# A change to a kernel

A Trainium2 kernel in raw Bass for eight cores. Each change is traced through the code before it is run; then its result is given, and at the end why.

## The inputs

From the reference program:

~~~python
kernel_name = 'mk_seq_postln_d1_jaxref_1024_f1c22a'
~~~

The reference program's inputs, by name, type and shape, before any split over the cores:

~~~text
L0_attn_src: float32 [2, 8192, 1024]
L0_attn_ln1_g: float32 [1024]
L0_attn_ln1_b: float32 [1024]
L0_attn_ln2_g: float32 [1024]
L0_attn_ln2_b: float32 [1024]
L0_attn_W1: float32 [1024, 4096]
L0_attn_b1: float32 [4096]
L0_attn_W2: float32 [4096, 1024]
L0_attn_b2: float32 [1024]
L0_ffn_Wg: float32 [8, 1024]
L0_ffn_bg: float32 [8]
L0_ffn_w1: float32 [8, 2048, 1024]
L0_ffn_w2: float32 [8, 1024, 1024]
~~~

## The kernel

This version passes the check below. Parts that the changes do not touch are left out, as marked.

~~~python
import numpy as np
import ml_dtypes
import concourse.bass as bass
import concourse.mybir as mybir
from concourse.bass_utils import run_bass_kernel_spmd
F32 = mybir.dt.float32
BF16 = mybir.dt.bfloat16
I32 = mybir.dt.int32
U32 = mybir.dt.uint32
AF = mybir.ActivationFunctionType
ALU = mybir.AluOpType
AX = mybir.AxisListType
NCORES = 8
T = 2048
HALO = 256
TH = T + 2 * HALO
D = 1024
DC = 8
H = 16
S = 8192
DFF = 4096
NHC = DFF // 128
NT = T // 128
NKT = TH // 128
NB = NT // 2
E = 8
MDFF = 2048
LN_EPS = 1e-5
CAP = 640
CT = CAP // 128
CH = CAP // 2
NSLOT = E * CAP
ROW = 1088
BIG = 4096.0
W_CT = 512
W_F = 520
W_S = 528
W_T = 536
PRE = (0, 1, 2, 4, 6)
NOS = 5
SBUF_BASE = 16512
SBUF_END = 229376 - 64
class Ctr:
    def __init__(self, nc, name):
        self.h = nc.alloc_semaphore(name)
        self.n = 0
    def inc(self, instr, k=1):
        instr.then_inc(self.h, k)
        self.n += k
        return (self.h, self.n)
    def now(self):
        return (self.h, self.n)
class Bump:
    def __init__(self, lo, hi):
        self.at, self.hi = lo, hi
    def take(self, nbytes):
        o = (self.at + 31) // 32 * 32
        self.at = o + nbytes
        assert self.at <= self.hi, (self.at, self.hi)
        return o
class Builder:
    def __init__(self):
        nc = self.nc = bass.Bass("TRN2", target_bir_lowering=False)
        assert nc.sbuf_base <= SBUF_BASE, nc.sbuf_base
        self.te, self.ve, self.se, self.sy, self.ge = nc.tensor, nc.vector, nc.scalar, nc.sync, nc.gpsimd
# ... lines 66 to 74 left out
        self.moe_entry()
    def wait(self, eng, *toks):
        for tok in toks:
            if tok is None:
                continue
            h, n = tok
            key = (eng.engine, id(h))
            if self.seen.get(key, 0) >= n:
                continue
            self.seen[key] = n
            eng.wait_ge(h, n)
    def dram(self):
        nc = self.nc
        def ext(name, shape, dt=F32):
            return nc.dram_tensor(name, shape, dt, kind="ExternalInput").ap()
        self.d_srcTB = ext("srcTB", [NKT, 128, DC, 128])
        self.d_srcP = ext("srcP", [TH, D])
        self.d_w1 = ext("w1", [D, DFF])
        self.d_w2 = ext("w2", [DFF, D])
# ... lines 94 to 104 left out
        self.d_out = nc.dram_tensor("out", [T, D], F32, kind="ExternalOutput").ap()
        self.d_y = nc.dram_tensor("y_d", [T, D], F32, kind="Internal").ap()
        self.d_acc = nc.dram_tensor("acc_d", [T, D], F32, kind="Internal").ap()
        self.d_pw1 = nc.dram_tensor("pw1_d", [len(PRE), 128, DC, MDFF], BF16, kind="Internal").ap()
        self.d_pw2 = nc.dram_tensor("pw2_d", [len(PRE), 128, DC, D], BF16, kind="Internal").ap()
        self.d_xg = nc.dram_tensor("xg_d", [NSLOT, ROW // 2], I32, kind="Internal").ap()
    def sbuf(self):
        nc = self.nc
        def at(name, shape, dt, off):
            return nc.alloc_sbuf_tensor_at(name, shape, dt, offset=off).ap()
        cb = Bump(SBUF_BASE, SBUF_BASE + 4352)
        def con(name, shape, dt):
            n = int(np.prod(shape[1:])) * (2 if dt == BF16 else 4)
            return at(name, shape, dt, cb.take(n))
        self.IDENT = con("ident_s", [128, 128], BF16)
# ... lines 120 to 127 left out
        self.VONES = con("vones_s", [128, NKT], BF16)
# ... lines 129 to 142 left out
        self.RD = [con(f"rd{k}_s", [128, 6], F32) for k in range(2)]
# ... lines 144 to 163 left out
        RO = W2O + 65536
        self.W1 = at("w1_s", [128, DC, DFF], BF16, W1O)
        self.W2 = at("w2_s", [128, NHC, D], BF16, W2O)
        nb = Bump(RO, SBUF_END)
# ... lines 168 to 173 left out
        RA = nb.at
        a = Bump(RA, SBUF_END)
        self.SRCB = at("srcb", [128, 7, DC, 128], BF16, a.take(7 * 2048))
        self.VTOK = at("vtok", [128, 7, H, 65], BF16, a.take(7 * 2080))
        self.SF = at("sf", [128, 6, D], F32, a.take(6 * 4096))
        x = Bump(W2O + 49152, W2O + 65536)
        self.ES = at("es", [128, 4, 1280], BF16, x.take(4 * 2560))
        self.TMP = at("tmpa", [128, 2, 384], F32, x.take(2 * 1536))
# ... lines 182 to 220 left out
        self.PS = nc.alloc_psum_tensor("ps", [128, 8, 512], F32).ap()
        self.PSB = self.PS.bitcast(BF16)
    def sems(self):
        nc = self.nc
        self.sT, self.sV, self.sS, self.sP = (Ctr(nc, "s_" + x) for x in "tvsp")
        self.cC = Ctr(nc, "c_const")
        self.cI = Ctr(nc, "c_ident")
        self.cKa, self.cKb = Ctr(nc, "c_ka"), Ctr(nc, "c_kb")
        self.cFa, self.cFb = Ctr(nc, "c_fa"), Ctr(nc, "c_fb")
        self.cB2 = Ctr(nc, "c_b2")
        self.cPW = [Ctr(nc, f"c_pw{k}") for k in range(len(PRE))]
        self.cSF = [Ctr(nc, f"c_sf{k}") for k in range(6)]
        self.cK = [Ctr(nc, f"c_k{k}") for k in range(7)]
        self.cYS = [Ctr(nc, f"c_ys{k}") for k in range(3)]
        self.cW1 = Ctr(nc, "c_w1")
        self.cW2 = Ctr(nc, "c_w2")
# ... lines 237 to 251 left out
    def preload_set(self, name):
        from concourse.hw_specs import get_activation_tables
        names = list(get_activation_tables(self.nc.m.arch).keys())
        self.se.add_instruction(mybir.InstLoadActFuncSet(
            name=self.nc.get_next_instruction_name(), act_func_set_id=names.index(name),
            ins=[], outs=[]))
    def stats(self, k, src):
        ve, sV = self.ve, self.sV
        ve.bn_stats(self.ST[k][:, 0:6], src[:, 0:512])
        self.wait(ve, sV.inc(ve.bn_stats(self.ST[k][:, 6:12], src[:, 512:1024])))
        self.wait(ve, sV.inc(ve.bn_aggr(self.MV[k], self.ST[k])))
        return sV.inc(ve.tensor_scalar_add(self.VE[k], self.MV[k][:, 1:2], LN_EPS))
    def rstd(self, k, v_ve):
        self.wait(self.ge, v_ve)
        return self.sP.inc(self.ge.tensor_tensor(self.RS[k], self.VE[k], self.MH, ALU.pow))
    def load_key(self, kt, *free):
        ge = self.ge
        self.wait(ge, *free)
        self.k_tok[kt] = self.cK[kt % 7].inc(ge.dma_start(out=self.SRCB[:, kt % 7], in_=self.d_srcTB[kt]), 16)
    def load_sf(self, kt, *free):
        sy = self.sy
        self.wait(sy, *free)
        self.sf_tok[kt] = self.cSF[kt % 6].inc(
            sy.dma_start(out=self.SF[:, (kt + 4) % 6], in_=self.d_srcP[128 * kt:128 * kt + 128, :]), 16)
    def build_v(self, kt, *free):
        ge, sl = self.ge, kt % 7
        self.wait(ge, *free)
        self.wait(ge, self.sf_tok[kt], self.v_const)
        ge.tensor_copy(self.VTOK[:, sl, :, 64:65], self.VONES[:, kt:kt + 1].unsqueeze(1).broadcast_to([128, H, 1]))
        self.vt_tok[kt] = self.sP.inc(ge.tensor_copy(
            self.VTOK[:, sl, :, 0:64], self.SF[:, (kt + 4) % 6].rearrange("p (h d) -> p h d", h=H)))
    def load_w(self, i):
        if i < 8:
            r = self.d_w1.rearrange("(c p) n -> p c n", p=128)
            self.w1_tok = self.cW1.inc(self.ge.dma_start(out=self.W1[:, i, :], in_=r[:, i, :]), 16)
        else:
            j = 4 * (i - 8)
            r = self.d_w2.rearrange("(c p) n -> p c n", p=128)
            self.w2_tok = self.cW2.inc(self.ge.dma_start(out=self.W2[:, j:j + 4, :], in_=r[:, j:j + 4, :]), 16)
    def prologue(self):
        te, ve, se, sy, ge = self.te, self.ve, self.se, self.sy, self.ge
        self.k_tok, self.sf_tok, self.vt_tok = {}, {}, {}
        for c, hp in ((self.cKa, 0), (self.cKb, 4)):
            tok = c.inc(ge.dma_start(out=self.SRCB[:, 0:5, hp:hp + 4, :],
                                     in_=self.d_srcTB[0:5, :, hp:hp + 4, :].rearrange("k p c n -> p k c n")), 16)
            if hp == 0:
                self.ka_tok = tok
        for kt in range(5):
            self.k_tok[kt] = self.cKb.now()
        v_ident = self.cI.inc(sy.dma_start(out=self.IDENT, in_=self.d_ident), 16)
        self.cC.inc(sy.dma_start(out=self.VONES, in_=self.d_vones), 16)
        self.v_const = self.cC.inc(sy.dma_start(out=self.TRI, in_=self.d_tri), 16)
        rows = self.d_srcP[0:640, :].rearrange("(k p) n -> p k n", p=128)
        for c, lo in ((self.cFa, 0), (self.cFb, 512)):
            c.inc(sy.dma_start(out=self.SF[:, 4:6, lo:lo + 512], in_=rows[:, 0:2, lo:lo + 512]), 16)
            c.inc(sy.dma_start(out=self.SF[:, 0:3, lo:lo + 512], in_=rows[:, 2:5, lo:lo + 512]), 16)
        for kt in range(5):
            self.sf_tok[kt] = self.cFb.now()
        self.load_sf(5)
        self.wait(ge, self.v_const)
        for kt in range(5):
            ge.tensor_copy(self.VTOK[:, kt, :, 64:65], self.VONES[:, kt:kt + 1].unsqueeze(1).broadcast_to([128, H, 1]))
        for half, c in ((0, self.cFa), (1, self.cFb)):
            self.wait(ge, c.now())
            for kt in range(5):
                tok = self.sP.inc(ge.tensor_copy(
                    self.VTOK[:, kt, 8 * half:8 * half + 8, 0:64],
                    self.SF[:, (kt + 4) % 6, 512 * half:512 * half + 512].rearrange("p (h d) -> p h d", h=8)))
                if half == 0:
                    self.va_tok = tok
                else:
                    self.vt_tok[kt] = tok
            if half == 0:
                self.load_key(5)
        self.load_key(6)
        for kt in (6, 7):
            self.load_sf(kt, self.vt_tok[kt - 6])
        ve.memset(self.ONESF, 1.0)
        ve.memset(self.ONESB, 1.0)
        ve.memset(self.MH, -0.5)
        ve.memzero(self.CZ)
        ve.memset(self.CO, 1.0)
        self.wait(ve, v_ident)
        v_id = self.sV.inc(ve.tensor_copy(self.IDENTF, self.IDENT))
        self.preload_set("exp_and_others")
        self.wait(te, self.ka_tok)
        t = self.sT.inc(te.matmul(self.PS[:, 0, :], self.SRCB[0:64, 2, 0, :], self.SRCB[0:64, 0:4, 0, :],
                                  start=True, stop=True))
        self.wait(ve, t)
        v = self.sV.inc(ve.tensor_reduce(self.MROW, self.PS[:, 0, :], AX.X, ALU.max))
        self.wait(te, v, v_id)
        t = self.sT.inc(te.matmul(self.PS[0:1, 1, 0:128], self.MROW, self.IDENTF, is_transpose=True,
                                  start=True, stop=True))
        self.wait(ve, t)
        v = self.sV.inc(ve.tensor_reduce(self.MROW[0:1, :], self.PS[0:1, 1, 0:128], AX.X, ALU.max))
        self.wait(te, v)
        t = self.sT.inc(te.matmul(self.PS[:, 1, 0:1], self.ONESF, self.MROW[0:1, :], start=True, stop=True))
        self.wait(ve, t)
        self.v_negm = self.sV.inc(ve.tensor_scalar(self.NEGM, self.PS[:, 1, 0:1], -1.0, 24.0, ALU.mult, ALU.add))
    def attention(self):
        te, ve, se, sy, ge = self.te, self.ve, self.se, self.sy, self.ge
        sT, sV, sS = self.sT, self.sV, self.sS
        PS, ES = self.PS, self.ES
        NU = NT * 8
        t_qk, t_pv, s_ex, v_mk, v_ev = {}, {}, {}, {}, {}
        self.wait(se, self.v_negm)
        self.wait(ve, self.v_const)
        self.wait(te, self.v_negm)
        tri = self.TRI.unsqueeze(1).broadcast_to([128, 2, 2, 128])
        def qk(n):
            i, hp = divmod(n, 8)
            b0 = 3 * (n % 2)
            if i > 0 or hp == 4:
                self.wait(te, *(self.k_tok[i + j] for j in range(5)))
            if n >= 2:
                self.wait(te, s_ex[n - 2])
            mm = t_e4 = None
            for j, hf in ((4, 0), (1, 1), (0, 0), (2, 1), (1, 0), (3, 1), (2, 0), (4, 1), (3, 0), (0, 1)):
                col = 896 * hf + 128 * j
                if (j, hf) == (0, 1):
                    self.wait(te, t_e4)
                mm = te.matmul(PS[:, b0 + col // 512, col % 512:col % 512 + 128],
                               self.SRCB[64 * hf:64 * hf + 64, (i + j) % 7, hp, :],
                               self.SRCB[64 * hf:64 * hf + 64, (i + 2) % 7, hp, :],
                               start=True, stop=True)
                if t_e4 is None:
                    t_e4 = sT.inc(mm)
            t_qk[n] = sT.inc(mm)
        def ex(n):
            b0 = 3 * (n % 2)
            self.wait(se, t_qk[n])
            if n >= 4:
                self.wait(se, t_pv[n - 4])
            src = bass.AP(PS.tensor, PS.offset + 512 * b0, [[4096, 128], [896, 2], [1, 640]])
            s_ex[n] = sS.inc(se.activation(ES[:, n % 4, :].rearrange("p (h k) -> p h k", h=2), src, AF.Exp,
                                           bias=self.NEGM))
        def mask(n):
            self.wait(ve, s_ex[n])
            e = bass.AP(ES.tensor, ES.offset + (n % 4) * 1280, [[5120, 128], [640, 2], [512, 2], [1, 128]])
            v_mk[n] = sV.inc(ve.tensor_mul(e, e, tri))
        def group(n):
            i, hp = divmod(n, 8)
            return 3 * i + hp // 3
        def pv(n):
            i, hp = divmod(n, 8)
            g = group(n)
            bank = 6 + g % 2
            if i == 0 and hp == 0:
                self.wait(te, self.va_tok)
            if i > 0 or hp == 4:
                self.wait(te, *(self.vt_tok[i + j] for j in range(5)))
            if hp % 3 == 0 and g >= 2:
                self.wait(te, v_ev[g - 2])
            self.wait(te, v_mk[n])
            mm = None
            for hf in range(2):
                c0 = 65 * (2 * (hp % 3) + hf)
                for j in range(5):
                    mm = te.matmul(PS[:, bank, c0:c0 + 65],
                                   ES[:, n % 4, 640 * hf + 128 * j:640 * hf + 128 * j + 128],
                                   self.VTOK[:, (i + j) % 7, 2 * hp + hf, :],
                                   start=(j == 0), stop=(j == 4))
            t_pv[n] = sT.inc(mm)
        def load_consts():
            for out, in_ in ((self.SUT, self.d_sut), (self.B1T, self.d_b1T), (self.MISC, self.d_misc),
                             (self.WG, self.d_wgT.rearrange("(c p) e -> p c e", p=128)),
                             (self.BG, self.d_bg.broadcast_to([128, E]))):
                self.c2_tok = self.cG1.inc(sy.dma_start(out=out, in_=in_), 16)
            self.cG1.inc(sy.dma_start(out=self.G1, in_=self.d_rows[0:1, :].broadcast_to([128, D])), 16)
            self.g1_tok = self.cG1.inc(sy.dma_start(out=self.B1, in_=self.d_rows[1:2, :].broadcast_to([128, D])), 16)
        def evict(n):
            i, hp = divmod(n, 8)
            if hp not in (2, 5, 7):
                return
            g = group(n)
            bank, k = 6 + g % 2, g % 2
            h0 = 6 * (hp // 3)
            nh = 6 if hp != 7 else 4
            p = PS[:, bank, 0:65 * nh].rearrange("p (h c) -> p h c", c=65)
            self.wait(ve, t_pv[n])
            self.wait(ve, sV.inc(ve.reciprocal(self.RD[k][:, 0:nh], p[:, :, 64])))
            tmp = self.TMP[:, k, 0:64 * nh].rearrange("p (h c) -> p h c", c=64)
            v_ev[g] = sV.inc(ve.tensor_mul(tmp, p[:, :, 0:64],
                                           self.RD[k][:, 0:nh].unsqueeze(2).broadcast_to([128, nh, 64])))
            self.wait(ve, v_ev[g], self.sf_tok[i + 2], self.vt_tok[i + 2])
            y = self.SF[:, i % 6, 64 * h0:64 * (h0 + nh)]
            v = sV.inc(ve.tensor_add(y, y, self.TMP[:, k, 0:64 * nh]))
            if hp == 7:
                self.wait(sy, v)
                self.ys_tok[i] = self.cYS[i % 3].inc(
                    sy.dma_start(out=self.d_y[128 * i:128 * i + 128, :], in_=self.SF[:, i % 6]), 16)
                if i == 0:
                    load_consts()
                if i >= 1 and i + 7 < NKT:
                    self.load_sf(i + 7, self.ys_tok[i - 1])
                if i in (3, 4):
                    self.load_u(i - 3)
# ... lines 449 to 451 left out
        for n in range(NU + 4):
            if n < NU:
                qk(n)
                ex(n)
            if 0 <= n - 1 < NU:
                mask(n - 1)
            if 0 <= n - 2 < NU:
                pv(n - 2)
            if 0 <= n - 4 < NU:
                evict(n - 4)
            if n % 8 == 3 and n < NU:
                i = n // 8
                if i + 5 < NKT:
                    self.build_v(i + 5, t_pv[8 * (i - 1) - 1] if i >= 2 else None)
                if i >= 1 and i + 6 < NKT:
                    self.load_key(i + 6, t_qk[8 * i - 1])
                if i < 12:
                    self.load_w(i)
                elif i >= 14:
# ... lines 471 to 481 left out
            if n == NU:
                self.wait(te, s_ex[NU - 2])
                for t in (0, 1):
                    self.prep_ut(t, self.vt_tok[NKT - 1], bank=2 - t)
        self.t_attn = t_pv[NU - 1]
        self.s_attn = s_ex[NU - 1]
        self.v_attn = sV.now()
    def load_u(self, t, *free):
        sy = self.sy
        self.wait(sy, self.ys_tok[t], *free)
        self.u_tok[t] = self.cU[t % 4].inc(sy.dma_start(out=self.U[t % 4], in_=self.d_y[128 * t:128 * t + 128, :]), 16)
    def load_sb(self, t, *free):
        sy = self.sy
        self.wait(sy, *free)
        self.sbl_tok[t] = self.cSB[t % 2].inc(
            sy.dma_start(out=self.SB[t % 2], in_=self.d_srcP[HALO + 128 * t:HALO + 128 * t + 128, :]), 16)
    def add_sb(self, t):
        ve = self.ve
        self.wait(ve, self.sbl_tok[t], self.g2_tok)
        self.v_sba[t] = self.sV.inc(ve.tensor_add(self.SB[t % 2], self.SB[t % 2], self.B2L))
    def prep_stats(self, t):
        self.wait(self.ve, self.u_tok[t])
        k = t % 2
        self.p_r1[t] = self.rstd(k, self.stats(k, self.U[t % 4]))
    def prep_affine(self, t):
        ve, se, ge, sV = self.ve, self.se, self.ge, self.sV
        k, u = t % 2, self.U[t % 4]
        self.wait(ve, self.g1_tok)
        self.wait(ve, sV.inc(ve.scalar_tensor_tensor(u, u, self.MV[k][:, 0:1], self.G1, ALU.subtract, ALU.mult)))
        self.wait(ve, self.p_r1[t])
        self.v_u[t] = sV.inc(ve.scalar_tensor_tensor(u, u, self.RS[k], self.B1, ALU.mult, ALU.add))
    def prep_cast(self, t):
        se = self.se
        self.wait(se, self.v_u[t], self.t_ut.get(t - 1), self.vt_tok[NKT - 1])
        self.s_ub[t] = self.sS.inc(se.copy(self.UBF1 if t == 1 else self.UBF, self.U[t % 4]))
    def transpose8(self, src, *toks, bank=3):
        te = self.te
        self.wait(te, *toks)
        if bank == 3:
            self.wait(te, self.x_bank3)
        mm = None
        for dc in range(DC):
            mm = te.matmul(self.PSB[:, bank, 128 * dc:128 * dc + 128], src[:, 128 * dc:128 * dc + 128], self.IDENT,
                           is_transpose=True, start=True, stop=True)
        return self.sT.inc(mm)
    def prep_ut(self, t, *free, bank=3):
        se = self.se
        self.t_ut[t] = self.transpose8(self.UBF1 if t == 1 else self.UBF, self.s_ub[t], bank=bank)
        self.wait(se, self.t_ut[t], *free)
        c = 128 * (t % 2)
        self.s_ut[t] = self.sS.inc(
            se.copy(self.UT[:, :, c:c + 128], self.PSB[:, bank, :].rearrange("p (c n) -> p c n", c=DC)))
        if bank == 3:
            self.x_bank3 = self.s_ut[t]
    def post(self, t):
        ve, se, sy, sV = self.ve, self.se, self.sy, self.sV
        k, u = 2 + t % 2, self.U[t % 4]
        b = 4 + 2 * (t % 2)
        self.wait(ve, self.t_f2[t], self.s_ub[t])
        self.v_f2[t] = sV.inc(ve.tensor_add(u, u, self.PS[:, b:b + 2, :].rearrange("p b n -> p (b n)")))
        self.wait(ve, self.v_f2[t])
        p = self.rstd(k, self.stats(k, u))
        self.wait(ve, sV.inc(ve.scalar_tensor_tensor(u, u, self.MV[k][:, 0:1], self.G2, ALU.subtract, ALU.mult)))
        self.wait(ve, p, self.v_sba[t])
        self.v_sb[t] = sV.inc(ve.scalar_tensor_tensor(u, u, self.RS[k], self.SB[t % 2], ALU.mult, ALU.add))
        self.wait(ve, self.v_sb[t])
        p = self.rstd(k, self.stats(k, u))
        self.wait(ve, p)
        self.v_x1[t] = sV.inc(ve.tensor_scalar(u, u, self.MV[k][:, 0:1], self.RS[k], ALU.subtract, ALU.mult))
        self.wait(sy, self.v_x1[t])
        self.ac_tok[t] = self.cAC[t % 4].inc(sy.dma_start(out=self.d_acc[128 * t:128 * t + 128, :], in_=u), 16)
        if t + 2 < NT:
            self.load_sb(t + 2, self.v_sb[t])
    def hi_cast(self, t):
        se = self.se
        self.wait(se, self.v_x1[t], self.sc_tok.get(t - 2), self.xi_tok if t % 2 else None)
        self.s_hi[t] = self.sS.inc(se.copy(self.HI[t % 2][:, 0:D], self.U[t % 4]))
    def low(self, t):
        ve = self.ve
        self.wait(ve, self.s_hi[t], self.t_lo.get(t - 1))
        self.v_lo[t] = self.sV.inc(ve.tensor_sub(self.LO, self.U[t % 4], self.HI[t % 2][:, 0:D]))
    def gate_hi(self, t):
        se = self.se
        tok = self.transpose8(self.HI[t % 2], self.s_hi[t])
        self.wait(se, tok, self.t_glo.get(t - 1))
        self.x_bank3 = self.s_ht[t] = self.sS.inc(
            se.copy(self.HT, self.PSB[:, 3, :].rearrange("p (c n) -> p c n", c=DC)))
    def gate_lo(self, t):
        te, se = self.te, self.se
        self.wait(te, self.s_ht[t], self.v_cum.get(t - 1))
        mm = None
        for dc in range(DC):
            mm = te.matmul(self.PS[:, 2, 0:16], self.HT[:, dc, :], self.WGC[:, dc, :], start=(dc == 0), stop=False)
        t_h = self.sT.inc(mm)
        self.t_lo[t] = tok = self.transpose8(self.LO, self.v_lo[t])
        self.wait(se, tok, t_h)
        self.x_bank3 = self.s_lt[t] = self.sS.inc(
            se.copy(self.HT, self.PSB[:, 3, :].rearrange("p (c n) -> p c n", c=DC)))
    def gate_mm(self, t):
        te, ve, se, sV = self.te, self.ve, self.se, self.sV
        g, PS = self.G, self.PS
        self.wait(te, self.s_lt[t])
        mm = None
        for dc in range(DC):
            mm = te.matmul(PS[:, 2, 0:8], self.HT[:, dc, :], self.WGC[:, dc, 0:8], start=False, stop=(dc == DC - 1))
        self.t_glo[t] = self.sT.inc(mm)
        w = lambda ins: self.wait(ve, sV.inc(ins))
        iota = self.MISC[:, 0:16].rearrange("p (a e) -> p a e", a=2)
        self.wait(ve, self.t_glo[t])
        w(ve.tensor_add(g["l1"], PS[:, 2, 8:16], self.BG))
        w(ve.tensor_add(g["lg"], PS[:, 2, 0:8], g["l1"]))
        w(ve.max(g["srt"], g["lg"]))
        sV.inc(ve.tensor_sub(g["df"], g["srt"][:, 1:2], g["srt"][:, 0:1]))
        v_df = sV.now()
        self.wait(se, v_df)
        s_ex = self.sS.inc(se.activation(g["ex"], g["df"], AF.Exp))
        w(ve.max_index(g["ix"], g["srt"], g["lg"]))
        w(ve.tensor_copy(g["ixf"], g["ix"][:, 0:2]))
        w(ve.tensor_tensor(g["oh"], iota, g["ixf"].unsqueeze(2).broadcast_to([128, 2, E]), ALU.is_equal))
        v_ind = sV.inc(ve.tensor_add(g["ind"], g["oh"][:, 0, :], g["oh"][:, 1, :]))
        sV.inc(ve.tensor_tensor(g["mm"][:, 0:1], g["ixf"][:, 0:1], g["ixf"][:, 1:2], ALU.min))
        w(ve.tensor_tensor(g["mm"][:, 1:2], g["ixf"][:, 0:1], g["ixf"][:, 1:2], ALU.max))
        w(ve.tensor_tensor(g["ohm"], iota, g["mm"].unsqueeze(2).broadcast_to([128, 2, E]), ALU.is_equal))
        hii = self.HII[t % 2]
        hif = hii.bitcast(F32)
        self.wait(ve, self.sc_tok.get(t - 2), self.xi_tok if t % 2 else self.v_hi0)
        sV.inc(ve.tensor_scalar(hii[:, W_F:W_F + 16].rearrange("p (a e) -> p a e", a=2), g["ohm"],
                                self.MISC[:, 32 + t:33 + t], BIG, ALU.mult, ALU.add))
        sV.inc(ve.tensor_scalar(hii[:, W_T:W_T + 1], self.MISC[:, 32 + t:33 + t], BIG, None, ALU.add))
        self.wait(ve, s_ex)
        w(ve.tensor_scalar_add(g["df"], g["ex"], 1.0))
        w(ve.reciprocal(g["w"][:, 0:1], g["df"]))
        w(ve.tensor_mul(g["w"][:, 1:2], g["ex"], g["w"][:, 0:1]))
        w(ve.tensor_mul(g["ow"], g["oh"], g["w"].unsqueeze(2).broadcast_to([128, 2, E])))
        w(ve.tensor_add(self.CTALL[:, t, :], g["ow"][:, 0, :], g["ow"][:, 1, :]))
        sV.inc(ve.tensor_copy(hif[:, W_CT:W_CT + 8], self.CTALL[:, t, :]))
        self.v_ind[t] = v_ind
    def gate_cnt(self, t):
        te, ve, ge, sV = self.te, self.ve, self.ge, self.sV
        g, PS = self.G, self.PS
# ... lines 622 to 628 left out
        w(ve.tensor_add(g["sl"], PS[:, 2, 16:24], self.BASEC))
# ... lines 630 to 638 left out
    def ffn(self):
        te, ve, se, sy, ge = self.te, self.ve, self.se, self.sy, self.ge
        sT, sV, sS = self.sT, self.sV, self.sS
# ... lines 642 to 653 left out
        self.cB2.inc(sy.dma_start(out=self.B2F, in_=self.d_rows[4:5, :].broadcast_to([3, D])), 16)
# ... lines 655 to 668 left out
        lo = self.LO[0:3, :]
        self.wait(ve, self.cB2.now())
        for k in range(3):
            self.wait(ve, sV.inc(ve.tensor_copy(lo, self.B2F)))
# ... lines 673 to 680 left out
        def clear_lists():
            self.wait(se, v_in)
            self.xi_tok = self.cXI.inc(se.dma_start(
                out=self.d_xg.rearrange("(t p) c -> p t c", p=128),
                in_=self.HII[1].unsqueeze(1).broadcast_to([128, NSLOT // 128, ROW // 2])), 16)
# ... lines 686 to 688 left out
        precast = self.precast_list()
        s_h = {}
        for b in range(NB):
# ... lines 692 to 696 left out
            for hc in range(NHC):
# ... lines 698 to 707 left out
                s_h[n] = sS.inc(se.activation(self.HQ[:, hc, :], self.PS[:, bank, 0:256], AF.Relu,
                                              bias=self.B1T[:, hc:hc + 1]))
                self.t_f1end = t1
                if b == 0 and hc == 20:
                    clear_lists()
                if b > 0:
                    if hc == 0:
# ... lines 715 to 734 left out
                    if hc == 28:
                        self.add_sb(ta)
                        self.add_sb(tb)
                    if hc == 4 and precast:
                        precast.pop(0)()
                if more and hc == 15:
                    if b > 0:
                        self.load_u(na, self.ac_tok[pa], self.s_hi[pa], self.v_lo[pa])
                        self.load_u(nb, self.ac_tok[pb], self.s_hi[pb], self.v_lo[pb])
                if more and hc == 22:
                    self.prep_stats(na)
                    self.prep_affine(na)
                if more and hc == 26:
                    self.prep_stats(nb)
                    self.prep_affine(nb)
            self.wait(te, self.w2_tok, v_b2, self.v_attn)
            if not more:
                self.early_expert_loads()
            for k, t in enumerate((ta, tb)):
# ... lines 754 to 761 left out
                for hc in range(NHC):
# ... lines 763 to 770 left out
                    if more and k == 0:
                        if hc == 2:
                            self.prep_cast(na)
                        if hc == 8:
                            self.prep_ut(na, self.t_f1end)
                        if hc == 16:
                            self.prep_cast(nb)
                        if hc == 22:
                            self.prep_ut(nb)
                    if k == 1:
                        if hc == 4 and precast:
                            precast.pop(0)()
                        if hc == 22:
                            self.hi_cast(ta)
                            self.low(ta)
                        if not more and hc == 25:
                            self.gate_hi(ta)
                        if not more and hc == 28:
                            self.gate_lo(ta)
                self.t_f2[t] = sT.inc(mm)
        while precast:
            precast.pop(0)()
        ta, tb = NT - 2, NT - 1
        self.post(tb)
        self.gate_mm(ta)
# ... lines 796 to 803 left out
    def early_expert_loads(self):
        self.e1_tok, self.e2_tok = {}, {}
        self.load_w1e(0, self.t_f1end)
    def precast_list(self):
        ge = self.ge
        def part(x, w, lo, hi):
            def go():
                src, dst = ((self.d_mw1, self.d_pw1), (self.d_mw2, self.d_pw2))[w]
                self.pw_tok[x] = self.cPW[x].inc(ge.dma_start(
                    out=dst[x][:, lo:hi, :],
                    in_=src[PRE[x]].rearrange("(c p) n -> p c n", p=128)[:, lo:hi, :]), 16)
            return go
# ... lines 816 to 820 left out
    def moe_entry(self):
        nc = self.nc
        te, ve, se, sy, ge = self.te, self.ve, self.se, self.sy, self.ge
        sV = self.sV
        g = self.G
        self.preload_set("silu_and_others")
        self.wait(ve, sV.now())
        self.wait(ve, sV.inc(ve.tensor_sub(g["sl"], self.BASEC, self.MISC[:, 24:32])))
        self.wait(ve, sV.inc(ve.tensor_reduce(g["df"], g["sl"], AX.X, ALU.max)))
        v_fl = sV.inc(ve.tensor_scalar(self.FLAG, g["df"], float(CAP), None, ALU.is_gt))
        for eng in (te, ve, se, sy, ge):
            self.wait(eng, v_fl)
        over = nc.values_load(self.FLAG[0:1, 0:1], min_val=0, max_val=1, skip_runtime_bounds_check_because="written as 0 or 1 by is_gt")
        with nc.If(over > 0):
# ... lines 835 to 837 left out
        with nc.Else():
            self.sparse()
    def load_w1e(self, e, *free):
        if e in PRE:
            self.wait(self.sy, self.pw_tok[PRE.index(e)], *free)
            self.e1_tok[e] = self.cE1[e % 2].inc(
                self.sy.dma_start(out=self.W1E[e % 2], in_=self.d_pw1[PRE.index(e)]), 16)
            return []
        def part(c):
            def go():
                self.wait(self.ge, *free)
                self.e1_tok[e] = self.cD1[e % 2].inc(self.ge.dma_start(
                    out=self.W1E[e % 2][:, c:c + 2, :],
                    in_=self.d_mw1[e].rearrange("(c p) n -> p c n", p=128)[:, c:c + 2, :]), 16)
            return go
        return [part(c) for c in (0, 2, 4, 6)]
    def load_w2e(self, e, *free):
        if e in PRE:
            self.wait(self.sy, self.pw_tok[PRE.index(e)], *free)
            self.e2_tok[e] = self.cE2[e % 2].inc(
                self.sy.dma_start(out=self.W2E[e % 2], in_=self.d_pw2[PRE.index(e)]), 16)
            return
        self.wait(self.ge, *free)
        self.e2_tok[e] = self.cD2[e % 2].inc(self.ge.dma_start(
            out=self.W2E[e % 2], in_=self.d_mw2[e].rearrange("(c p) n -> p c n", p=128)), 16)
    def sparse(self):
        te, ve, se, sy, ge = self.te, self.ve, self.se, self.sy, self.ge
        sT, sV, sS, sP = self.sT, self.sV, self.sS, self.sP
        PS, PSB = self.PS, self.PSB
        xg_tok, ga_tok, gs_tok, os_tok = {}, {}, {}, {}
        t_xt, s_xt, t_w1, t_w2, v_y, v_o = {}, {}, {}, {}, {}, {}
        end_b = (self.t_f2end, self.v_cum[NT - 1], self.s_lt[NT - 1], self.sc_tok[NT - 1], self.sc_tok[NT - 2],
                 *(self.ac_tok[t] for t in range(NT - 4, NT)))
        def load_xg(e, *free):
            self.wait(sy, *free)
            xg_tok[e] = self.cXG[e % 2].inc(sy.dma_start(
                out=self.XGI[e % 2],
                in_=self.d_xg[CAP * e:CAP * e + CAP, :].rearrange("(t p) c -> p t c", p=128)), 16)
# ... lines 876 to 998 left out
                    def finish(gi=gi, sl=sl, q=q, p_r=p_r, k=k, t=t, e=e):
                        o = gi % NOS
                        self.wait(ve, p_r, os_tok.get(gi - NOS))
                        v_o[gi] = sV.inc(ve.tensor_scalar(self.OS[o], self.GA[sl], self.MV[q][:, 0:1], self.RS[q],
                                                          ALU.subtract, ALU.mult))
                        self.wait(ge, v_o[gi])
                        os_tok[gi] = self.cOS[o].inc(ge.indirect_dma_start(
                            out=self.d_out, out_offset=bass.IndirectOffsetOnAxis(ap=self.XGI[k][:, t, W_S + e:W_S + e + 1], axis=0),
                            in_=self.OS[o], in_offset=None, bounds_check=self.r_tok, oob_is_err=False), 16)
# ... lines 1008 to 1021 left out
        for c in self.cGS:
            self.wait(ge, c.now())
    def dense(self):
        nc = self.nc
        te, ve, se, sy, ge = self.te, self.ve, self.se, self.sy, self.ge
        fT, fV, fS, fP = (Ctr(nc, "f_" + x) for x in "tvsp")
        fD, fO = Ctr(nc, "f_d"), Ctr(nc, "f_o")
        PS, PSB = self.PS, self.PSB
# ... lines 1030 to 1032 left out
        for eng in (te, ve, se, sy, ge):
            self.wait(eng, *end_b)
        self.wait(ge, *self.e1_tok.values(), *self.e2_tok.values())
        W1E, W2E = self.W1E[0], self.W2E[0]
        o_tok = t_end = v_end = None
        for c in range(4):
            rows = self.d_acc[512 * c:512 * c + 512, :].rearrange("(t p) n -> p t n", p=128)
            self.wait(ge, t_end, v_end, o_tok)
            fD.inc(ge.dma_start(out=self.FX, in_=rows), 16)
            self.wait(ge, fD.now())
            d_x = fD.inc(ge.dma_start(out=self.FY, in_=rows), 16)
            self.wait(te, d_x)
            for t in range(4):
                if t:
                    self.wait(te, fS.now())
                mm = None
                for dc in range(DC):
# ... lines 1050 to 1052 left out
                fS.inc(se.copy(self.FXT[:, :, 128 * t:128 * t + 128],
                               PSB[:, 0, :].rearrange("p (c n) -> p c n", c=DC)))
            self.wait(te, fS.now())
            for e in range(E):
                self.wait(ge, t_end, v_end, d_x)
                fD.inc(ge.dma_start(out=W1E, in_=self.d_mw1[e].rearrange("(c p) n -> p c n", p=128)), 16)
                self.wait(ge, fD.now())
                d_w = fD.inc(ge.dma_start(out=W2E, in_=self.d_mw2[e].rearrange("(c p) n -> p c n", p=128)), 16)
                self.wait(te, d_w, v_end)
                for j in range(DC):
                    if j:
                        self.wait(te, fV.now())
                    mm = None
                    for x in range(2):
# ... lines 1067 to 1071 left out
                    if j:
                        self.wait(se, fV.now())
                    s = fS.inc(se.activation(self.FSG, PS[:, 0, :], AF.Silu))
                    self.wait(ve, s, tt)
                    fV.inc(ve.tensor_mul(self.FA[:, j, :], self.FSG, PS[:, 1, :]))
                self.wait(te, fV.now())
                for t in range(4):
                    if t:
                        self.wait(te, fV.now())
                    mm = None
                    for hf in range(2):
# ... lines 1083 to 1104 left out
_NC_CACHE = {}
def get_nc():
    if "nc" not in _NC_CACHE:
        _NC_CACHE["nc"] = Builder().nc
    return _NC_CACHE["nc"]
def make_inputs(core, X):
    bf = ml_dtypes.bfloat16
    b, t0 = core // 4, 2048 * (core % 4)
    src = np.asarray(X["L0_attn_src"][b], np.float32)
    pad = np.zeros((TH, D), np.float32)
    lo, hi = max(0, t0 - HALO), min(S, t0 + T + HALO)
    pad[lo - (t0 - HALO):hi - (t0 - HALO)] = src[lo:hi]
    srcTB = np.ascontiguousarray(pad.reshape(NKT, 128, DC, 128).transpose(0, 3, 2, 1))
    inside = (np.arange(TH) + t0 - HALO >= 0) & (np.arange(TH) + t0 - HALO < S)
    vones = inside.reshape(NKT, 128).T.astype(np.float32).astype(bf)
    k = np.arange(128)[:, None]
# ... lines 1121 to 1123 left out
    misc[:, 0:16] = np.tile(np.arange(8), 2)[None, :]
    misc[0:3, 16:19] = np.eye(3)
    misc[:, 24:32] = (np.arange(8) * CAP)[None, :]
    misc[:, 32:48] = np.arange(16)[None, :] * 128 + np.arange(128)[:, None] - BIG
    f = lambda n: np.asarray(X[n], np.float32)
    return {
        "srcTB": srcTB,
        "srcP": pad,
        "w1": np.ascontiguousarray(f("L0_attn_W1")),
        "w2": np.ascontiguousarray(f("L0_attn_W2")),
# ... lines 1134 to 1146 left out
def kernel(**inputs):
    nc = get_nc()
    in_maps = [make_inputs(c, inputs) for c in range(NCORES)]
    res = run_bass_kernel_spmd(nc, in_maps, core_ids=list(range(NCORES)))
    out = np.empty((2, S, D), np.float32)
    for c in range(NCORES):
        b, t0 = c // 4, 2048 * (c % 4)
        out[b, t0:t0 + T] = np.asarray(res.results[c]["out"])
    return out
~~~

## The check

Each version is built for the chip and then run in the instruction-level simulator with its race detector on. The run must end, and the outputs must be finite and agree with the reference within bounds. A version can fail by a data race, a semaphore race, a deadlock, NaN or inf, wrong values, a read of memory that it has not written, or a refusal by the build. The simulator fills memory that was never written with NaN and refuses most reads of bytes that still belong to an earlier tile.

## Change 1, to the kernel above

~~~diff
--- before.py
+++ after.py
@@ -36,7 +36,7 @@
 W_F = 520
 W_S = 528
 W_T = 536
-PRE = (0, 1, 2, 4, 6)
+PRE = (0, 1, 3, 5)
 NOS = 5
 SBUF_BASE = 16512
 SBUF_END = 229376 - 64
@@ -87,7 +87,6 @@
         nc = self.nc
         def ext(name, shape, dt=F32):
             return nc.dram_tensor(name, shape, dt, kind="ExternalInput").ap()
-        self.d_srcTB = ext("srcTB", [NKT, 128, DC, 128])
         self.d_srcP = ext("srcP", [TH, D])
         self.d_w1 = ext("w1", [D, DFF])
         self.d_w2 = ext("w2", [DFF, D])
@@ -174,7 +173,7 @@
         RA = nb.at
         a = Bump(RA, SBUF_END)
         self.SRCB = at("srcb", [128, 7, DC, 128], BF16, a.take(7 * 2048))
-        self.VTOK = at("vtok", [128, 7, H, 65], BF16, a.take(7 * 2080))
+        self.VTOK = at("vtok", [128, 7, 8, 130], BF16, a.take(7 * 2080))
         self.SF = at("sf", [128, 6, D], F32, a.take(6 * 4096))
         x = Bump(W2O + 49152, W2O + 65536)
         self.ES = at("es", [128, 4, 1280], BF16, x.take(4 * 2560))
@@ -225,12 +224,10 @@
         self.sT, self.sV, self.sS, self.sP = (Ctr(nc, "s_" + x) for x in "tvsp")
         self.cC = Ctr(nc, "c_const")
         self.cI = Ctr(nc, "c_ident")
-        self.cKa, self.cKb = Ctr(nc, "c_ka"), Ctr(nc, "c_kb")
         self.cFa, self.cFb = Ctr(nc, "c_fa"), Ctr(nc, "c_fb")
         self.cB2 = Ctr(nc, "c_b2")
         self.cPW = [Ctr(nc, f"c_pw{k}") for k in range(len(PRE))]
         self.cSF = [Ctr(nc, f"c_sf{k}") for k in range(6)]
-        self.cK = [Ctr(nc, f"c_k{k}") for k in range(7)]
         self.cYS = [Ctr(nc, f"c_ys{k}") for k in range(3)]
         self.cW1 = Ctr(nc, "c_w1")
         self.cW2 = Ctr(nc, "c_w2")
@@ -264,10 +261,18 @@
     def rstd(self, k, v_ve):
         self.wait(self.ge, v_ve)
         return self.sP.inc(self.ge.tensor_tensor(self.RS[k], self.VE[k], self.MH, ALU.pow))
-    def load_key(self, kt, *free):
-        ge = self.ge
-        self.wait(ge, *free)
-        self.k_tok[kt] = self.cK[kt % 7].inc(ge.dma_start(out=self.SRCB[:, kt % 7], in_=self.d_srcTB[kt]), 16)
+    def key_blocks(self, kt, hp, n, bank, col):
+        mm = None
+        for j in range(n):
+            mm = self.te.matmul(self.PSB[:, bank, col + 128 * j:col + 128 * j + 128],
+                                self.VTOK[:, kt % 7, hp + j, 1:129], self.IDENT,
+                                is_transpose=True, start=True, stop=True)
+        return self.sT.inc(mm)
+    def key_copy(self, eng, ctr, kt, hp, n, bank, col, *toks):
+        self.wait(eng, *toks)
+        dst = self.SRCB[:, kt % 7, hp:hp + n, :]
+        src = self.PSB[:, bank, col:col + 128 * n].rearrange("p (c k) -> p c k", c=n)
+        return ctr.inc(eng.tensor_copy(dst, src) if eng is self.ve else eng.copy(dst, src))
     def load_sf(self, kt, *free):
         sy = self.sy
         self.wait(sy, *free)
@@ -277,9 +282,9 @@
         ge, sl = self.ge, kt % 7
         self.wait(ge, *free)
         self.wait(ge, self.sf_tok[kt], self.v_const)
-        ge.tensor_copy(self.VTOK[:, sl, :, 64:65], self.VONES[:, kt:kt + 1].unsqueeze(1).broadcast_to([128, H, 1]))
+        ge.tensor_copy(self.VTOK[:, sl, :, 0:130:129], self.VONES[:, kt:kt + 1].unsqueeze(1).broadcast_to([128, 8, 2]))
         self.vt_tok[kt] = self.sP.inc(ge.tensor_copy(
-            self.VTOK[:, sl, :, 0:64], self.SF[:, (kt + 4) % 6].rearrange("p (h d) -> p h d", h=H)))
+            self.VTOK[:, sl, :, 1:129], self.SF[:, (kt + 4) % 6].rearrange("p (c n) -> p c n", c=8)))
     def load_w(self, i):
         if i < 8:
             r = self.d_w1.rearrange("(c p) n -> p c n", p=128)
@@ -291,13 +296,6 @@
     def prologue(self):
         te, ve, se, sy, ge = self.te, self.ve, self.se, self.sy, self.ge
         self.k_tok, self.sf_tok, self.vt_tok = {}, {}, {}
-        for c, hp in ((self.cKa, 0), (self.cKb, 4)):
-            tok = c.inc(ge.dma_start(out=self.SRCB[:, 0:5, hp:hp + 4, :],
-                                     in_=self.d_srcTB[0:5, :, hp:hp + 4, :].rearrange("k p c n -> p k c n")), 16)
-            if hp == 0:
-                self.ka_tok = tok
-        for kt in range(5):
-            self.k_tok[kt] = self.cKb.now()
         v_ident = self.cI.inc(sy.dma_start(out=self.IDENT, in_=self.d_ident), 16)
         self.cC.inc(sy.dma_start(out=self.VONES, in_=self.d_vones), 16)
         self.v_const = self.cC.inc(sy.dma_start(out=self.TRI, in_=self.d_tri), 16)
@@ -310,20 +308,17 @@
         self.load_sf(5)
         self.wait(ge, self.v_const)
         for kt in range(5):
-            ge.tensor_copy(self.VTOK[:, kt, :, 64:65], self.VONES[:, kt:kt + 1].unsqueeze(1).broadcast_to([128, H, 1]))
+            ge.tensor_copy(self.VTOK[:, kt, :, 0:130:129], self.VONES[:, kt:kt + 1].unsqueeze(1).broadcast_to([128, 8, 2]))
         for half, c in ((0, self.cFa), (1, self.cFb)):
             self.wait(ge, c.now())
             for kt in range(5):
                 tok = self.sP.inc(ge.tensor_copy(
-                    self.VTOK[:, kt, 8 * half:8 * half + 8, 0:64],
-                    self.SF[:, (kt + 4) % 6, 512 * half:512 * half + 512].rearrange("p (h d) -> p h d", h=8)))
-                if half == 0:
-                    self.va_tok = tok
-                else:
+                    self.VTOK[:, kt, 4 * half:4 * half + 4, 1:129],
+                    self.SF[:, (kt + 4) % 6, 512 * half:512 * half + 512].rearrange("p (c n) -> p c n", c=4)))
+                if half:
                     self.vt_tok[kt] = tok
             if half == 0:
-                self.load_key(5)
-        self.load_key(6)
+                self.va_tok = tok
         for kt in (6, 7):
             self.load_sf(kt, self.vt_tok[kt - 6])
         ve.memset(self.ONESF, 1.0)
@@ -334,7 +329,11 @@
         self.wait(ve, v_ident)
         v_id = self.sV.inc(ve.tensor_copy(self.IDENTF, self.IDENT))
         self.preload_set("exp_and_others")
-        self.wait(te, self.ka_tok)
+        self.wait(te, self.va_tok, v_ident)
+        t_k = [self.key_blocks(kt, 0, 4, kt, 0) for kt in range(5)]
+        self.k_half = [self.key_copy(*((ve, self.sV) if kt % 2 else (se, self.sS)), kt, 0, 4, kt, 0, t_k[kt])
+                       for kt in range(5)]
+        self.wait(te, *self.k_half)
         t = self.sT.inc(te.matmul(self.PS[:, 0, :], self.SRCB[0:64, 2, 0, :], self.SRCB[0:64, 0:4, 0, :],
                                   start=True, stop=True))
         self.wait(ve, t)
@@ -353,7 +352,7 @@
         sT, sV, sS = self.sT, self.sV, self.sS
         PS, ES = self.PS, self.ES
         NU = NT * 8
-        t_qk, t_pv, s_ex, v_mk, v_ev = {}, {}, {}, {}, {}
+        t_qk, t_pv, s_ex, v_mk, v_ev, t_kb, v_kc = {}, {}, {}, {}, {}, {}, {}
         self.wait(se, self.v_negm)
         self.wait(ve, self.v_const)
         self.wait(te, self.v_negm)
@@ -364,7 +363,11 @@
             if i > 0 or hp == 4:
                 self.wait(te, *(self.k_tok[i + j] for j in range(5)))
             if n >= 2:
-                self.wait(te, s_ex[n - 2])
+                self.wait(te, s_ex[n - 2], v_kc.get(n - 2))
+            kt = i + 5
+            if kt < NKT and 3 <= hp < 7:
+                self.wait(te, self.vt_tok[kt])
+                t_kb[n] = self.key_blocks(kt, 2 * (hp - 3), 2, b0 + 1, 256)
             mm = t_e4 = None
             for j, hf in ((4, 0), (1, 1), (0, 0), (2, 1), (1, 0), (3, 1), (2, 0), (4, 1), (3, 0), (0, 1)):
                 col = 896 * hf + 128 * j
@@ -385,6 +388,20 @@
             src = bass.AP(PS.tensor, PS.offset + 512 * b0, [[4096, 128], [896, 2], [1, 640]])
             s_ex[n] = sS.inc(se.activation(ES[:, n % 4, :].rearrange("p (h k) -> p h k", h=2), src, AF.Exp,
                                            bias=self.NEGM))
+        def second_halves():
+            free = None
+            self.wait(te, self.vt_tok[4])
+            for kt in range(5):
+                eng, ctr = (ve, sV) if kt % 2 else (se, sS)
+                if kt >= 2:
+                    self.wait(te, self.k_tok[kt - 2])
+                t = self.key_blocks(kt, 4, 4, 7, 512 * (kt % 2))
+                self.k_tok[kt] = self.key_copy(eng, ctr, kt, 4, 4, 7, 512 * (kt % 2), t)
+        def key_part(n):
+            if n in t_kb:
+                i, hp = divmod(n, 8)
+                v_kc[n] = self.key_copy(ve, sV, i + 5, 2 * (hp - 3), 2, 3 * (n % 2) + 1, 256, t_kb[n], s_ex[n])
+                self.k_tok[i + 5] = v_kc[n]
         def mask(n):
             self.wait(ve, s_ex[n])
             e = bass.AP(ES.tensor, ES.offset + (n % 4) * 1280, [[5120, 128], [640, 2], [512, 2], [1, 128]])
@@ -402,14 +419,16 @@
                 self.wait(te, *(self.vt_tok[i + j] for j in range(5)))
             if hp % 3 == 0 and g >= 2:
                 self.wait(te, v_ev[g - 2])
+            if g == 1:
+                self.wait(te, self.k_tok[3], self.k_tok[4])
             self.wait(te, v_mk[n])
             mm = None
             for hf in range(2):
-                c0 = 65 * (2 * (hp % 3) + hf)
+                c0 = 130 * (hp % 3) + 65 * hf
                 for j in range(5):
                     mm = te.matmul(PS[:, bank, c0:c0 + 65],
                                    ES[:, n % 4, 640 * hf + 128 * j:640 * hf + 128 * j + 128],
-                                   self.VTOK[:, (i + j) % 7, 2 * hp + hf, :],
+                                   self.VTOK[:, (i + j) % 7, hp, 65 * hf:65 * hf + 65],
                                    start=(j == 0), stop=(j == 4))
             t_pv[n] = sT.inc(mm)
         def load_consts():
@@ -427,12 +446,14 @@
             bank, k = 6 + g % 2, g % 2
             h0 = 6 * (hp // 3)
             nh = 6 if hp != 7 else 4
-            p = PS[:, bank, 0:65 * nh].rearrange("p (h c) -> p h c", c=65)
+            base, pairs = PS.offset + 512 * bank, nh // 2
+            sums = bass.AP(PS.tensor, base, [[4096, 128], [130, pairs], [129, 2]])
+            vals = bass.AP(PS.tensor, base + 1, [[4096, 128], [130, pairs], [64, 2], [1, 64]])
+            rd = self.RD[k][:, 0:nh].rearrange("p (c h) -> p c h", h=2)
             self.wait(ve, t_pv[n])
-            self.wait(ve, sV.inc(ve.reciprocal(self.RD[k][:, 0:nh], p[:, :, 64])))
-            tmp = self.TMP[:, k, 0:64 * nh].rearrange("p (h c) -> p h c", c=64)
-            v_ev[g] = sV.inc(ve.tensor_mul(tmp, p[:, :, 0:64],
-                                           self.RD[k][:, 0:nh].unsqueeze(2).broadcast_to([128, nh, 64])))
+            self.wait(ve, sV.inc(ve.reciprocal(rd, sums)))
+            tmp = self.TMP[:, k, 0:64 * nh].rearrange("p (c h d) -> p c h d", h=2, d=64)
+            v_ev[g] = sV.inc(ve.tensor_mul(tmp, vals, rd.unsqueeze(3).broadcast_to([128, pairs, 2, 64])))
             self.wait(ve, v_ev[g], self.sf_tok[i + 2], self.vt_tok[i + 2])
             y = self.SF[:, i % 6, 64 * h0:64 * (h0 + nh)]
             v = sV.inc(ve.tensor_add(y, y, self.TMP[:, k, 0:64 * nh]))
@@ -453,18 +474,20 @@
             if n < NU:
                 qk(n)
                 ex(n)
+            if n == 1:
+                second_halves()
             if 0 <= n - 1 < NU:
+                key_part(n - 1)
                 mask(n - 1)
             if 0 <= n - 2 < NU:
                 pv(n - 2)
             if 0 <= n - 4 < NU:
                 evict(n - 4)
+            if n % 8 == 0 and n < NU and n // 8 + 5 < NKT:
+                i = n // 8
+                self.build_v(i + 5, t_pv[8 * (i - 1) - 1] if i >= 2 else None)
             if n % 8 == 3 and n < NU:
                 i = n // 8
-                if i + 5 < NKT:
-                    self.build_v(i + 5, t_pv[8 * (i - 1) - 1] if i >= 2 else None)
-                if i >= 1 and i + 6 < NKT:
-                    self.load_key(i + 6, t_qk[8 * i - 1])
                 if i < 12:
                     self.load_w(i)
                 elif i >= 14:
@@ -708,7 +731,7 @@
                 s_h[n] = sS.inc(se.activation(self.HQ[:, hc, :], self.PS[:, bank, 0:256], AF.Relu,
                                               bias=self.B1T[:, hc:hc + 1]))
                 self.t_f1end = t1
-                if b == 0 and hc == 20:
+                if b == 0 and hc == 8:
                     clear_lists()
                 if b > 0:
                     if hc == 0:
@@ -735,18 +758,16 @@
                     if hc == 28:
                         self.add_sb(ta)
                         self.add_sb(tb)
-                    if hc == 4 and precast:
-                        precast.pop(0)()
-                if more and hc == 15:
-                    if b > 0:
+                    if hc == 26:
+                        for go in precast[2 * b - 2:2 * b]:
+                            go()
+                    if more and hc == 2:
                         self.load_u(na, self.ac_tok[pa], self.s_hi[pa], self.v_lo[pa])
+                    if more and hc == 15:
                         self.load_u(nb, self.ac_tok[pb], self.s_hi[pb], self.v_lo[pb])
                 if more and hc == 22:
                     self.prep_stats(na)
                     self.prep_affine(na)
-                if more and hc == 26:
-                    self.prep_stats(nb)
-                    self.prep_affine(nb)
             self.wait(te, self.w2_tok, v_b2, self.v_attn)
             if not more:
                 self.early_expert_loads()
@@ -773,13 +794,13 @@
                             self.prep_cast(na)
                         if hc == 8:
                             self.prep_ut(na, self.t_f1end)
-                        if hc == 16:
+                            self.prep_stats(nb)
+                            self.prep_affine(nb)
+                        if hc == 20:
                             self.prep_cast(nb)
-                        if hc == 22:
+                        if hc == 27:
                             self.prep_ut(nb)
                     if k == 1:
-                        if hc == 4 and precast:
-                            precast.pop(0)()
                         if hc == 22:
                             self.hi_cast(ta)
                             self.low(ta)
@@ -788,8 +809,6 @@
                         if not more and hc == 28:
                             self.gate_lo(ta)
                 self.t_f2[t] = sT.inc(mm)
-        while precast:
-            precast.pop(0)()
         ta, tb = NT - 2, NT - 1
         self.post(tb)
         self.gate_mm(ta)
@@ -1114,7 +1133,6 @@
     pad = np.zeros((TH, D), np.float32)
     lo, hi = max(0, t0 - HALO), min(S, t0 + T + HALO)
     pad[lo - (t0 - HALO):hi - (t0 - HALO)] = src[lo:hi]
-    srcTB = np.ascontiguousarray(pad.reshape(NKT, 128, DC, 128).transpose(0, 3, 2, 1))
     inside = (np.arange(TH) + t0 - HALO >= 0) & (np.arange(TH) + t0 - HALO < S)
     vones = inside.reshape(NKT, 128).T.astype(np.float32).astype(bf)
     k = np.arange(128)[:, None]
@@ -1127,7 +1145,6 @@
     misc[:, 32:48] = np.arange(16)[None, :] * 128 + np.arange(128)[:, None] - BIG
     f = lambda n: np.asarray(X[n], np.float32)
     return {
-        "srcTB": srcTB,
         "srcP": pad,
         "w1": np.ascontiguousarray(f("L0_attn_W1")),
         "w2": np.ascontiguousarray(f("L0_attn_W2")),
~~~

### Trace

1. The hunks, in order.
- `PRE` shrinks to four experts; `d_pw1`, `d_pw2`, `cPW` follow `len(PRE)`.
- `d_srcTB`, `cKa`, `cKb`, `cK`, `load_key` and the host `srcTB` go.
- `VTOK` becomes `[128, 7, 8, 130]` bf16, still 2080 bytes per slot.
- New `key_blocks` (PE transposes of `VTOK` into `PSB`) and `key_copy` (VectorE or ScalarE copy into `SRCB`).
- `build_v` and the prologue write ones at columns 0 and 129, values at 1:129.
- The prologue transposes chunks 0:4 of keys 0..4 into banks 0..4.
- `qk` waits on `v_kc[n-2]` and transposes into bank `b0 + 1`, bf16 columns 256:512.
- `second_halves` uses bank 7; `key_part` copies and sets `k_tok`.
- `pv` and `evict` use the 130-column layout; `pv` waits on `k_tok[3]`, `k_tok[4]` at g == 1.
- `build_v` moves to `n % 8 == 0`.
- `ffn`: `clear_lists`, precast, `load_u` and the `nb` preparation move.

2. Prologue. Who writes `VTOK[:, kt, 0:4, 1:129]` before the transposes? The half-0 GpSimd copies. `va_tok` is the count after the fifth, and TensorE waits on it and on `v_ident`. Key kt goes to bank kt, copied by one engine only: ScalarE for banks 0, 2, 4 and VectorE for banks 1, 3. `self.wait(te, *self.k_half)` precedes the matmul into `PS[:, 0, :]` that reads `SRCB[0:64, 0:4, 0, :]`. The bf16 operand starts at element 1, a multiple of its element size, and the transpose outputs are even runs on 4-byte boundaries. Closed.

3. `qk` transposes. The scores sit at `col = 896 * hf + 128 * j`: 0..639 and 896..1535. In bank `b0 + 1` that is fp32 0..127 and 384..511. bf16 256:512 is fp32 128..255, a gap that the exp pattern `[[896, 2], [1, 640]]` skips. `key_part(n)` waits on `t_kb[n]` and `s_ex[n]`, so ScalarE has finished that bank and `t_qk[n]` has passed. The next TensorE write there, `qk(n+2)`, waits on `v_kc.get(n - 2)`; `key_part(n)` is issued in trip n+1, so the token exists. For i = 0: n = 3..6 write chunks 0:2, 2:4, 4:6, 6:8 of key 5, and `k_tok[5]` ends as `v_kc[6]`, awaited by `qk(8)`. These waits hold.

4. Removed `load_key` wait, `t_qk[8 * i - 1]`. The slot `(i+5) % 7` last held key i-2, last read by `qk` of tile i-2. The copy waits on `t_kb[n]`, a later TensorE matmul, and the Trainium skill (PSUM) states that matmuls complete in program order. The old reads are done.

5. `build_v` at n = 8i. It needs `sf_tok[i+5]`. i = 0: `load_sf(5)`; i = 1, 2: the prologue's keys 6, 7; i = 3: `load_sf(8)` from `evict(15)` in trip 19, before trip 24; i = 14: key 19 from `evict(103)` in trip 107, before trip 112. The `VTOK` slot is freed by `t_pv[8 * (i - 1) - 1]`, issued in trip 8i-7, and it also follows the earlier transposes of that slot. `SF` reuse: `load_sf(i+7)` waits on `ys_tok[i-1]`, which follows `evict`'s wait on `vt_tok[i+1]`. No cycle appears.

6. `second_halves`, trip 1, run by hand. All five use bank 7.
- TensorE waits `vt_tok[4]`.
- kt = 0: four transposes into bf16 0:512, token T0. ScalarE waits T0 and copies: S0.
- kt = 1: `if kt >= 2` is false, so no wait; four transposes into bf16 512:1024, token T1. VectorE waits T1 and copies: V1.
- kt = 2: waits `k_tok[0]` = S0, writes 0:512. ScalarE copies: S2.
- kt = 3: waits V1, writes 512:1024. VectorE copies: V3.
- kt = 4: waits S2, writes 0:512. ScalarE copies: S4.

`PSB[:, 7, :]` is 1024 bf16, 2 KiB, so both halves are one bank over all 128 partitions.

7. Are the two halves of bank 7 kept apart in time? By address they are: each half is rewritten only after its own reader. By bank they are not. S0 waits only on T0 (plus ScalarE's own earlier `ex(1)`). The kt = 1 transposes wait on nothing from ScalarE, and S0 does not wait on T1. A TensorE write and a ScalarE read of bank 7 are unordered. V1 waits only on T1, not on S0: a VectorE read and a ScalarE read of bank 7 are unordered. The kt = 2 transposes wait on S0 but not V1, and kt = 3 waits on V1 but not S2. The Trainium skill (PSUM) states that any two engines on one bank and quadrant at once collide, at disjoint columns and read against read included, and that PSUM is to be guarded by bank, not by address. No printed line supplies that order: `wait` only drops already seen counts. This is a PSUM bank conflict in trip 1.

8. After `second_halves`. `pv(3)` (g = 1, bank 7) waits on V3 and S4, the last copy on each engine, so it is clear of them. `qk(4)` waits on `k_tok[0..4]` before reading chunks 4:8; `qk(0..3)` use chunks 0..3 from `k_half`. Both are ordered.

9. Layout in `pv` and `evict`. For hf = 0 the operand 0:65 is [one, head 2hp]; for hf = 1, 65:130 is [head 2hp+1, one]. `c0 = 130 * (hp % 3) + 65 * hf` reaches 325 + 65 = 390 ≤ 512. Sums land at pair offsets 0 and 129, matching `[129, 2]`. Values land at 1..64 and 65..128, matching `base + 1` with `[64, 2], [1, 64]`. The partition step 4096 is the `PS` row. Heads come out in order into `TMP`. The values agree.

10. `ffn`. b = 1..7 runs `precast[0:2]` to `precast[12:14]`, 14 entries, and the draining `while precast` is gone. The list length is in lines left out of `precast_list`, so completeness is not decided here. `load_u(na, ...)` at hc == 2 needs `ac_tok[pa]`, `s_hi[pa]`, `v_lo[pa]`; `hi_cast(ta)` and `low(ta)` ran in the previous block at k == 1, hc == 22, while the place of `post` is in lines left out. `prep_stats(nb)`, `prep_affine(nb)` at hc 8, `prep_cast(nb)` at 20 and `prep_ut(nb)` at 27 keep their token order, and `prep_cast` waits on `t_ut.get(t - 1)` for `UBF`. `clear_lists` keeps `self.wait(se, v_in)`.

11. Weighing. Shapes, layout and the `qk`/`key_part` guards check out, and no printed line gives a build refusal. The missing order in step 7 exists on every schedule and is met in attention's second trip, ahead of anything in `ffn`. The risk to the forecast is a detector that judges only by address. The forecast is a data race: the bank 7 conflict in `second_halves`.

Verdict before the run: it fails with a data race (chance of passing: 25 in 100).

### Result

The version failed with a data race.

~~~text
PsumBankConflict: PSUM bank conflict (core 0): Activation READ(ps) and the earlier PE WRITE(ps) both use PSUM bank 7, partitions 0-31, and nothing orders them: the earlier instruction is PE instruction #51 and engine Activation is only synchronized with PE instructions through #47.
Prior Instruction I-288 :  PE Matmult out=[dt.bfloat16@ps_set+8064:[[8192, 128], [1, 128]]] in=[dt.bfloat16@ident_s_47_set:[[128, 128], [1, 128]], dt.bfloat16@vtok_107_set+1951:[[7280, 128], [1, 128]]] start_tensor_calc=True stop_tensor_calc=True is_transpose=True tile_size=(128, 128) tile_position=(0, 0)  update:S[s_t]++1
Current Instruction I-284 : ACT TensorCopy out=[dt.bfloat16@srcb_106_set+512:[[7168, 128], [1, 512]]] in=[dt.bfloat16@ps_set+7168:[[8192, 128], [1, 512]]]  update:S[s_s]++1
~~~

## Trying a fix

Step 7 found it: I-284 is ScalarE's kt = 0 copy from element 7168, and I-288 is PE #51, the last kt = 1 transpose; ScalarE waited only through #47. The repair gives each copying engine its own bank, 6 or 7, and moves the `pv` guard to g == 0.

~~~diff
--- before.py
+++ after.py
@@ -396,6 +396,6 @@
                 if kt >= 2:
                     self.wait(te, self.k_tok[kt - 2])
-                t = self.key_blocks(kt, 4, 4, 7, 512 * (kt % 2))
-                self.k_tok[kt] = self.key_copy(eng, ctr, kt, 4, 4, 7, 512 * (kt % 2), t)
+                t = self.key_blocks(kt, 4, 4, 6 + kt % 2, 0)
+                self.k_tok[kt] = self.key_copy(eng, ctr, kt, 4, 4, 6 + kt % 2, 0, t)
         def key_part(n):
             if n in t_kb:
@@ -420,5 +420,5 @@
             if hp % 3 == 0 and g >= 2:
                 self.wait(te, v_ev[g - 2])
-            if g == 1:
+            if g == 0:
                 self.wait(te, self.k_tok[3], self.k_tok[4])
             self.wait(te, v_mk[n])
~~~

Bank 6 then has only TensorE and ScalarE, bank 7 only TensorE and VectorE, and the wait on `k_tok[kt - 2]` orders each rewrite. Bank 6 is idle until `pv(0)`, which now waits for both last copies; those precede it on every engine's queue, so no cycle forms. The remaining risk is a fault hidden later: the length of the precast list and the expert loads under the new `PRE` rest on left-out lines. Chance of passing: 77 in 100.

The patched version passed the check.

The pass confirms that bank 7's missing order was the only fault the check reports; the patched version was not run on a chip. It cures the fault. `pv(0)` writes bank 6 and for that needs only `k_tok[4]`, so the wait on `k_tok[3]` could stay at g == 1. That bank 6 has only TensorE and ScalarE holds only within `second_halves`: `evict` later reads it on VectorE, after `t_pv[n]`, which follows the guard in `pv(0)`. "Bank 6 is idle until `pv(0)`" is false: the transposes of keys 0, 2 and 4 write it in trip 1.

## Why change 1 failed

The rule that decides the case comes from the Trainium skill (PSUM): two engines on one bank and quadrant must be ordered, whatever the addresses. Before the change, `SRCB` was filled by DMA from `d_srcTB`, without PSUM, and bank 7 was first written by `pv` at g == 1. A chip would be harmed whenever the two accesses overlap: that page reports `PSUM_COLLISION`, status 1004 and wrong reads.

The trace in hindsight. Step 7 decided it, on step 6's hand run; both hold.

The further bank 7 pairs of step 7 (V1 with S0, kt = 2 with V1, kt = 3 with S2) were not reported, and the patched version no longer has them, since each bank has one copying engine there. Step 11's doubt is settled: the detector judges by bank and quadrant.

Step 10 rested on left-out lines: the `precast_list` length, the place of `post` and the meaning of `pa`. The patched version keeps those `ffn` lines and the `qk`/`key_part` transposes, so both pass in the simulator.

To carry over. When a change ping-pongs between two column halves of one PSUM bank, check that each engine's access to that bank is ordered, by a wait or a chain of waits, against every other engine's access in the same 32-partition quadrant, not only against the access to the same half.
